# A change to a kernel

A Trainium2 kernel in raw Bass. Each change is traced through the code before it is run; then its result is given, and at the end why.

## The inputs

The reference program's inputs, by name, type and shape:

~~~text
L0_attn_hidden_states: float32 [4, 256, 512]
L0_attn_Wqkv: float32 [512, 544]
L0_attn_Wo: float32 [512, 512]
L0_ffn_qweight_gu: uint32 [64, 2752]
L0_ffn_qzeros_gu: uint32 [4, 344]
L0_ffn_scales_gu: float32 [4, 2752]
L0_ffn_g_idx_gu: int32 [512]
L0_ffn_qweight_down: uint32 [172, 512]
L0_ffn_qzeros_down: uint32 [10, 64]
L0_ffn_scales_down: float32 [10, 512]
L0_ffn_g_idx_down: int32 [1376]
~~~

## The kernel

This version passes the check below. Parts that the changes do not touch are left out, as marked.

~~~python
from contextlib import ExitStack
import numpy as np
import concourse.bass as bass
from concourse import mybir
F32 = mybir.dt.float32
F32R = mybir.dt.float32r
I32 = mybir.dt.int32
U8 = mybir.dt.uint8
BF16 = mybir.dt.bfloat16
ALU = mybir.AluOpType
ACT = mybir.ActivationFunctionType
AX_X = mybir.AxisListType.X
P = 128
EPS = 1e-5
STEP = 32
def alibi_slopes(n):
    cp2 = 2 ** int(np.floor(np.log2(n)))
    base = 2.0 ** (-2.0 ** (-(np.log2(cp2) - 3)))
    return [float(np.float32(v)) for v in base ** np.arange(1, n + 1, dtype=np.float64)]
class Steps:
    def __init__(self, eng, sem, base=0):
        self.eng, self.sem, self.base, self.n = eng, sem, base, 0
    def did(self, ins):
        ins.then_inc(self.sem, 1)
        self.n += 1
    def wait(self):
        self.eng.wait_ge(self.sem, self.base + self.n)
def macaron_block(nc, x_in, w_qkv, w_o, qw_gu, qz_gu, sc_gu, gi_gu, qw_d, qz_d, sc_d, gi_d, out):
    B, S, D = x_in.shape
    T = B * S
    HD = (w_qkv.shape[1] - D) // 2
    NH = D // HD
    F = qw_d.shape[0] * 8
    G_GU, G_D = sc_gu.shape[0], sc_d.shape[0]
    TT = T // P
    KT = D // P
    NJ = (F + P - 1) // P
    HALF = 4 * P
    NHALF = T // HALF
    SEC = (0, 3, 7, NJ)
    SECW = (SEC[1] * P, (SEC[2] - SEC[1]) * P, F - SEC[2] * P)
    NO = NH // 8
    NU = 3 * NO
    NS = NH // 2
    ROWS1 = list(range(SEC[1], NJ)) + list(range(SEC[1]))
    SLOPES = alibi_slopes(NH)
    WPR = F // 8
    assert (D, HD, S, TT % 4, NHALF) == (512, 16, 2 * P, 0, 2)
    def jw(j):
        return min(P, F - j * P)
    x_tiles = x_in.rearrange("b (t p) d -> (b t) p d", p=P)
    out_tiles = out.rearrange("b (t p) d -> (b t) p d", p=P)
    spill = [None] + [nc.dram_tensor(f"gate_up_part{n}", (P, 2 * KT * 2 * SECW[n]), F32, kind="Internal").ap()
                      for n in (1, 2)]
    s_rows = [nc.dram_tensor(f"scale_rows{n}", (G_GU, 2 * w), F32, kind="Internal").ap()
              for n, w in enumerate(SECW)]
    z_rows = [nc.dram_tensor(f"zero_rows{n}", (G_GU, 2 * w // 4), F32, kind="Internal").ap()
              for n, w in enumerate(SECW)]
    q_rows = nc.dram_tensor("q_rows", (B, 2, P, KT * S), F32, kind="Internal").ap()
    slope_rows = nc.dram_tensor("slope_rows", (2, HD, NS * S), F32, kind="Internal").ap()
    d_rows = nc.dram_tensor("down_rows", (G_D, D + D // 4), F32, kind="Internal").ap()
    at = [(nc.sbuf_base + 255) // 256 * 256]
    def place(name, shape, dt, size):
        t = nc.alloc_sbuf_tensor_at(name, shape, dt, offset=at[0])
        n = int(np.prod(shape[1:])) * size
        at[0] += (n + 63) // 64 * 64
        return t
# ... lines 68 to 73 left out
    ident = place("ident", [P, P], F32, 4)
# ... lines 75 to 96 left out
    zs = [place(f"zs{n}", [P, KT, 2, w], U8, 1) for n, w in enumerate(SECW)]
    at[0] = max(at[0], dq_at + 4 * (KT * (D + 9 * HD) + KT * D + KT * S))
    ff_at = at[0] = (at[0] + 255) // 256 * 256
    sil = place("sil", [P, 2, HALF], F32, 4)
    hf = place("hf", [P, 2, HALF], F32, 4)
    hs = place("hs", [P, 2, 2, HALF], F32R, 4)
    tail_at = at[0]
    w_mid = place("w_mid", [P, 2, KT, 2, SECW[1]], F32R, 4)
    w_far = place("w_far", [P, 2, KT, 2, SECW[2]], F32R, 4)
    w_sec = (w_near, w_mid, w_far)
    top = at[0]
    at[0] = ff_at
    zw = place("zw", [64, WPR], I32, 4)
    zi = place("zi", [64, F], I32, 4)
    z8 = place("z8", [64, F], U8, 1)
    assert at[0] <= tail_at
    at[0] = dq_at
    wqkv = place("wqkv", [P, KT, D + 9 * HD], F32, 4)
    wo = place("wo", [P, KT, D], F32, 4)
    xa = place("xa", [P, KT, S], F32, 4)
    assert at[0] <= ff_at
    at[0] = ff_at
    pt_b = place("pt_b", [P, 4, 2, S], F32, 4)
    at_t = place("at_t", [P, 2, KT, S], F32, 4)
    assert at[0] <= tail_at
    qp_a = place("qp_a", [P, NS, S], F32R, 4)
    qst = place("qst", [P, 2, KT, S], F32R, 4)
    kp = place("kp", [P, 3, S], F32R, 4)
    kconst = place("kconst", [P, S], F32, 4)
    vp = place("vp", [P, 3, 2, 2, 2 * HD], F32, 4)
    nm = place("nm", [P, 2, NH], F32, 4)
    two = place("two", [P, 2, S], F32R, 4)
    far_at = tail_at + 2 * KT * 2 * SECW[1] * 4
    assert at[0] <= far_at
# ... lines 131 to 143 left out
    with ctx:
        bank = [ctx.enter_context(nc.psum_tensor(f"bank{n}", [P, 512], F32)) for n in range(6)]
        wide = ctx.enter_context(nc.psum_tensor("bank6_7", [P, 1024], F32))
        bank += [wide[:, 0:512], wide[:, 512:1024]]
        def sem(name):
            return ctx.enter_context(nc.semaphore(name))
# ... lines 150 to 202 left out
        w_zeros = sem("k_weight_gaps_zeroed")
        a_xt = sem("attn_xt_ready")
        a_kv = sem("kv_projected")
        a_khi = sem("k_hi_ready")
# ... lines 207 to 211 left out
        q_out = [sem(f"q_rows_in_dram{b}") for b in range(B)]
        q_in = [sem(f"q_rows_placed{b}") for b in range(B)]
        a_s = sem("scores_done")
        a_max = sem("max_ready")
        a_mt = sem("max_transposed")
        a_mhi = sem("max_hi_ready")
        a_mlo = sem("max_lo_ready")
        m_in = [sem(f"max_rows_placed{b}") for b in range(B)]
        a_st = sem("shifted_scores_t_done")
        a_exp = sem("exp_done")
        a_sel = sem("exp_masked")
        a_near = sem("first_keys_times_v")
        a_pv = sem("all_keys_times_v")
        a_even = sem("even_heads_taken")
        a_odd = sem("odd_heads_added")
        a_sw = sem("sums_swapped")
        a_norm = sem("attn_normed")
        a_y = sem("attn_projected")
        a_x = sem("attn_x_updated")
        stored = sem("out_stored")
        block = ctx.enter_context(nc.Block())
        def tile_no(kind, s, t):
            return {"ffn": 4 * s + t + (8 if s >= 2 else 0), "attn": 8 + 2 * s + t}[kind]
        def jt(s, p):
            return ROWS1[p] if s == 1 else p
        def score_units(b, n):
            if b == 0:
                return [(1, 4 + n)] if 1 <= n < 8 else []
            if b == 1 and n < 9:
                k = 4 * (n // 3) + (0, 2, 3)[n % 3]
                return [(2, k), (2, k + 1)] if n % 3 == 0 else [(2, k)]
            if b == 1:
                return {10: [(3, 0)], 11: [(3, 1), (3, 2)]}.get(n, [])
            return [(3, 3 + n)] if b == 2 and n < 9 else []
        def gate_bank(s, p):
            return bank[4] if s < 2 else bank[0 if (s, p) == (2, 1) else 6]
        def up_bank(s, p):
            return bank[5] if s < 2 else bank[1 if (s, p) == (2, 1) else 7]
        def acc(s, t):
            return bank[t] if s < 2 else bank[(4, 2, 3, 5)[t]]
        def fill_steps(n):
            count = (0, 1, 2, 0, 2, 2, 0, 1, 2, 0, 2, 2, 2)
            return range(sum(count[:n]), sum(count[:n + 1]))
        def ln_bank(b, t):
            return bank[6 + t] if b == 0 else (bank[7 - t] if b == 1 else bank[t])
        def kv_bank(b):
            return bank[6 + b] if b < 2 else bank[0]
        def q_bank(b, h):
            return bank[6 + h] if b == 0 else (bank[7 - h] if b == 1 else bank[1 - h])
        def out_bank(b, t):
            return (bank[1 - t], bank[t], bank[4 + t], bank[t])[b]
        def normed(b):
            return xa if b == B - 1 else at_t[:, (b + 1) % 2, :, :]
        def section(j):
            n = 0 if j < SEC[1] else (1 if j < SEC[2] else 2)
            return n, slice((j - SEC[n]) * P, (j - SEC[n]) * P + jw(j))
        def w_gu(part, kt, gu, j):
            n, cols = section(j)
            return w_sec[n][:, part, kt, gu, cols]
        def gu_weights(part, j):
            n, cols = section(j)
            return w_sec[n][:, part, :, :, cols]
        def gu_product(j):
            return wide[:, 0:8 * jw(j)].rearrange("p (k g n) -> p k g n", k=KT, g=2)
        def d_weights(part, j):
            return w_d[0:jw(j), j, part, :]
        def tr_bank(s, t):
            return (bank[t], bank[6 + t % 2], bank[t % 2], bank[t % 2])[s]
        @block.sync
        def _(sp):
            def load_raw(j):
                if j >= 3:
                    sp.wait_ge(gu_w, j - 2)
                for e in range(2):
                    src = bass.AP(qw_gu.tensor, j * P, [[2 * F, D // 8], [F, 2], [1, jw(j)]])
                    dst = raw[64 * e:64 * e + 64, j % 3, 0:2 * jw(j)].rearrange("p (g n) -> p g n", g=2)
                    sp.dma_start(dst, src).then_inc(raw_in[j % 3], 16)
            def load_raw_d(j):
                if j >= 2:
                    sp.wait_ge(d_w, j - 1)
                src = bass.AP(qw_d.tensor, j * (P // 8) * D, [[D, jw(j) // 8], [0, 8], [1, D]])
                sp.dma_start(raw_d[0:jw(j), j % 2, :], src).then_inc(raw_d_in[j % 2], 16)
            for t in range(4):
                sp.dma_start(x[:, t, :], x_tiles[t]).then_inc(x_in_s[t], 16)
# ... lines 296 to 308 left out
            load_raw_d(1)
            for j in range(3, NJ + 1):
                if j < NJ:
                    load_raw(j)
                load_raw_d(j - 1)
                if j == 4:
                    for t in range(4, TT):
                        sp.dma_start(x[:, t, :], x_tiles[t]).then_inc(x_in_s[4], 16)
            sp.wait_ge(d_lo, NJ)
            sp.wait_ge(gu_lo, NJ)
            qkv_rows = w_qkv.rearrange("(k p) n -> p k n", p=P)
            sp.dma_start(wqkv[:, :, 0:D], qkv_rows[:, :, 0:D]).then_inc(aw_in, 16)
            sp.dma_start(wqkv[:, :, D + 8 * HD:D + 9 * HD], qkv_rows[:, :, D + HD:D + 2 * HD])\
                .then_inc(aw_in, 16)
            for c in (0, 2, 3, 4, 6, 7):
                cols = slice(D + c * HD, D + (c + 1) * HD)
                sp.dma_start(wqkv[:, :, cols], qkv_rows[:, :, D:D + HD]).then_inc(aw_in, 16)
            wo_rows = w_o.rearrange("(m o r) n -> m r o n", m=4, o=NO)
            for m in range(4):
                sp.dma_start(wo[32 * m:32 * m + 32, :, :], wo_rows[m]).then_inc(aw_in, 16)
            for n in (1, 2):
                part = w_sec[n][:, :, :, :, :].bitcast(F32).rearrange("p a k g n -> p (a k g n)")
                sp.dma_start(spill[n], part).then_inc(spilled, 16)
            sp.wait_ge(spilled, 32)
            sp.wait_ge(slopes_wide, 1)
# ... lines 334 to 342 left out
            def constant_rows(b):
                dst = qp[b][:, :, :].bitcast(F32).rearrange("p h q -> p (h q)")
                for s in range(2):
                    sp.dma_start(dst[64 * s + 16:64 * s + 32, :], slope_rows[s]).then_inc(q_in[b], 16)
            def q_to_dram(b, h):
                sp.wait_ge(a_qhi, 2 * b + h + 1)
                sp.wait_ge(a_qlo, 2 * b + h + 1)
                for part in range(2):
                    sp.dma_start(q_rows[b, part, :, 2 * h * S:2 * (h + 1) * S],
                                 qst[:, part, 2 * h:2 * h + 2, :].bitcast(F32).rearrange("p m q -> p (m q)"))\
                        .then_inc(q_out[b], 16)
            def q_to_rows(b, h):
                sp.wait_ge(q_out[b], 64 if b == 1 else 32 * (h + 1))
                dst = qp[b][:, :, :].bitcast(F32).rearrange("p (o m) q -> p o (m q)", o=NO)
                for s in range(2):
                    for row0, part in ((0, 0), (32, 1), (48, 0)):
                        src = bass.AP(q_rows.tensor, ((2 * b + part) * P + HD * s) * KT * S + 2 * h * S,
                                      [[KT * S, HD], [2 * HD * KT * S, NO], [1, 2 * S]])
                        rows = dst[64 * s + row0:64 * s + row0 + HD, :, 2 * h * S:2 * (h + 1) * S]
                        sp.dma_start(rows, src).then_inc(q_in[b], 16)
            constant_rows(0)
            for h in range(2):
# ... lines 365 to 397 left out
        def _(pool):
            st = Steps(pool, pool_step)
            st.did(nc.gpsimd.iota(pid[:, 0:1], [[0, 1]], base=0, channel_multiplier=1))
            nc.gpsimd.memset(gidx[:, KT + NJ - 1:KT + NJ], 0).then_inc(gi_zeroed, 1)
            nc.gpsimd.memset(low4[:, :], 15).then_inc(low4_ok, 1)
            st.did(nc.gpsimd.memset(ident[:, :], 0.0))
            st.did(nc.gpsimd.memset(swap[:, :], 0.0))
            st.did(nc.gpsimd.memset(slope_in[:, :], 0.0))
            nc.gpsimd.memset(hot[:, :], 0.0).then_inc(hot_ok, 1)
            st.wait()
            nc.gpsimd.affine_select(out=ident[:, :], in_=ident[:, :], compare_op=ALU.not_equal, fill=1.0,
# ... lines 409 to 411 left out
            def groups(cols, count):
                g, neg = gidx[:, cols], gneg[:, cols]
                st.did(nc.gpsimd.tensor_scalar(neg, g, 0.0, float(count), ALU.is_lt, ALU.mult))
                st.wait()
                st.did(nc.gpsimd.tensor_tensor(g, neg, g, ALU.add))
                st.wait()
                st.did(nc.gpsimd.tensor_scalar(g, g, float(count - 1), 0.0, ALU.min, ALU.max))
            def group_of(col):
                return bass.IndirectOffsetOnAxis(ap=gidx[:, col:col + 1], axis=0)
            def gather_scales(n, kt):
                s = w_sec[n][:, 0, kt, :, :].rearrange("p g n -> p (g n)").bitcast(F32)
                nc.gpsimd.indirect_dma_start(s, None, s_rows[n], group_of(kt)).then_inc(gathered[n], 16)
            def gather_zeros(n, kt):
                z = zs[n][:, kt, :, :].rearrange("p g n -> p (g n)").bitcast(F32)
                nc.gpsimd.indirect_dma_start(z, None, z_rows[n], group_of(kt)).then_inc(gathered[n], 16)
            def gather_down(j):
                row = bass.IndirectOffsetOnAxis(ap=gidx[0:jw(j), KT + j:KT + j + 1], axis=0)
                dst = w_d[0:jw(j), j, :, :].rearrange("p a n -> p (a n)")[:, 0:D + D // 4].bitcast(F32)
                nc.gpsimd.indirect_dma_start(dst, None, d_rows, row).then_inc(d_gathered[j], 16)
            pool.wait_ge(gi_sel, 2)
            groups(slice(0, KT), G_GU)
# ... lines 433 to 443 left out
            for kt in range(KT):
# ... lines 445 to 447 left out
                gather_zeros(1, kt)
                if kt == 1:
                    pool.wait_ge(d_rows_ok, 32)
                    gather_down(0)
            gather_down(1)
            gather_down(2)
            pool.wait_ge(s_ok[2], 16)
            pool.wait_ge(z_ok[2], 16)
            for kt in range(KT):
                gather_scales(2, kt)
                gather_zeros(2, kt)
            gather_down(3)
            for j in range(4, NJ):
                gather_down(j)
            pool.wait_ge(d_lo, NJ)
            pool.wait_ge(gu_lo, NJ)
            for c in (1, 5):
                nc.gpsimd.memset(wqkv[:, :, D + c * HD:D + (c + 1) * HD], 0.0).then_inc(w_zeros, 1)
            pool.wait_ge(spilled, 32)
            pool.wait_ge(up_ok, NJ + 4)
            pool.wait_ge(slopes_ok, 4)
            nc.gpsimd.tensor_copy(qp_a[:, :, :],
                                  slope_in[:, :].unsqueeze(2).to_broadcast([P, NS, S])).then_inc(slopes_wide, 1)
            steps = kp[:, 2, :]
            st.did(nc.gpsimd.memset(kconst[:, :], 1.0))
            st.wait()
            st.did(nc.gpsimd.affine_select(out=kconst[:, :], in_=kconst[:, :], compare_op=ALU.is_ge, fill=0.0,
                                           base=3 * STEP, pattern=[[1, S]], channel_multiplier=-STEP))
            st.wait()
            nc.gpsimd.affine_select(out=steps, in_=kconst[:, :], compare_op=ALU.is_ge, fill=0.0, base=-2 * STEP - 1,
                                    pattern=[[-1, S]], channel_multiplier=STEP).then_inc(steps_ok, 1)
            pool.wait_ge(steps_ok, 1)
            st.did(nc.gpsimd.iota(kconst[:, :], [[1, S]], base=-P, channel_multiplier=0,
                                  allow_small_or_imprecise_dtypes=True))
            pool.wait_ge(masks_ok, 3)
# ... lines 483 to 487 left out
            st.wait()
            nc.gpsimd.tensor_tensor(kconst[:, :], kconst[:, :], far, ALU.add).then_inc(k_base, 1)
            pool.wait_ge(k_base, 1)
            nc.gpsimd.memset(vp[:, :, :, :, :], 1.0).then_inc(v_ones, 1)
            for b in range(B):
                for n in range(NU):
# ... lines 494 to 503 left out
        def _(act):
            gu3 = sc_gu.rearrange("r (g n) -> r g n", g=2)
            def scale_rows(n, cols, src):
                act.dma_start(s_rows[n].rearrange("r (g n) -> r g n", g=2)[:, :, cols], gu3[:, :, src])\
                    .then_inc(s_ok[n], 16)
# ... lines 509 to 525 left out
            def xt_high(s, t):
                act.wait_ge(tr_ok, tile_no("ffn", s, t) + 1)
                src = tr_bank(s, t)[:, :].rearrange("p (k n) -> p k n", k=KT)
                nc.scalar.copy(xt[:, 0, :, t * P:(t + 1) * P], src).then_inc(xt_hi, 1)
            def gu_high(j):
                act.wait_ge(gu_w, j + 1)
                nc.scalar.copy(gu_weights(0, j), gu_product(j)).then_inc(gu_hi, 1)
            def d_high(j):
                act.wait_ge(d_w, j + 1)
                nc.scalar.copy(d_weights(0, j), wf[0:jw(j), j % 2, :]).then_inc(d_hi, 1)
            def silu(s, p):
                n = NJ * s + p
                act.wait_ge(gate_ok, n + 1)
                if n >= 2:
                    act.wait_ge(h_ok, n - 1)
                if n == 0:
                    for done in z_ok:
                        act.wait_ge(done, 16)
                    act.wait_ge(d_rows_ok, 32)
                nc.scalar.activation(sil[0:jw(jt(s, p)), n % 2, :], gate_bank(s, p)[0:jw(jt(s, p)), :], ACT.Silu)\
                    .then_inc(sil_ok, 1)
            def h_high(s, p):
                n = NJ * s + p
                act.wait_ge(h_ok, n + 1)
                if n >= 2:
                    act.wait_ge(down_ok, n - 1)
                if (s, p) == (2, 1):
                    act.wait_ge(a_y, 2 * (B - 1))
                nc.scalar.copy(hs[0:jw(jt(s, p)), n % 2, 0, :], hf[0:jw(jt(s, p)), n % 2, :]).then_inc(h_hi, 1)
            def x_copy(b, t):
                act.wait_ge(tr_ok, tile_no("attn", b, t) + 1)
                nc.scalar.copy(xa[:, :, t * P:(t + 1) * P],
                               ln_bank(b, t)[:, :].rearrange("p (k n) -> p k n", k=KT)).then_inc(a_xt, 1)
            def k_high(b):
                act.wait_ge(a_kv, b + 1)
                act.wait_ge(a_kp, b)
                if b >= 2:
                    act.wait_ge(m_in[b - 2], 64)
                nc.scalar.copy(two[:, 0, :], kv_bank(b)[:, 0:S]).then_inc(a_khi, 1)
            def q_high(b, h):
                act.wait_ge(a_q, 2 * b + h + 1)
                if b >= 1 and h == 0:
                    act.wait_ge(q_out[b - 1], 64)
                src = q_bank(b, h)[:, :].rearrange("p (m q) -> p m q", m=2)
                nc.scalar.activation(qst[:, 0, 2 * h:2 * h + 2, :], src, ACT.Copy, scale=HD ** -0.5)\
                    .then_inc(a_qhi, 1)
            def max_high(b):
                act.wait_ge(a_mt, b + 1)
                act.wait_ge(a_kp, min(b + 2, B))
                nc.scalar.copy(two[0:NH, 0, :], bank[6][0:NH, 0:S]).then_inc(a_mhi, 1)
            def max_to_rows(b):
                act.wait_ge(a_mhi, b + 1)
                act.wait_ge(a_mlo, b + 1)
                act.wait_ge(q_in[b], 16 * 14)
                for s in range(2):
                    for r in range(2):
                        act.dma_start(qp[b][64 * s + 18 + r:64 * s + 19 + r, :, :].bitcast(F32),
                                      two[s:NH:2, r, :].bitcast(F32)).then_inc(m_in[b], 16)
            def exps(b, n):
                o, u = divmod(n, 3)
                g, e = NO * b + o, NU * b + n
                if u < 2 and g >= 2:
                    act.wait_ge(a_near, g - 1)
                if u == 2 and g >= 1:
                    act.wait_ge(a_pv, g)
                for s in range(2):
                    act.wait_ge(a_st, 2 * e + s + 1)
                    dst = pt[o % 2][:, 2 * u:2 * u + 2, s, :] if u < 2 else pt_far[:, :, s, :]
                    src = bank[4 + s][:, :].rearrange("p (h q) -> p h q", h=2 if u < 2 else 4)
                    nc.scalar.activation(dst, src, ACT.Exp).then_inc(a_exp, 1)
            def even_heads(g):
                act.wait_ge(a_pv, g + 1)
                if g >= 1:
                    act.wait_ge(a_norm, 2 * g)
                    act.wait_ge(a_sw, g)
                for dst, m in ((num, 4), (den, 5)):
                    nc.scalar.activation(dst[:, :], bank[2][:, 0:S], ACT.Copy, scale=pmask[:, m:m + 1])\
                        .then_inc(a_even, 1)
            for t in range(4):
                xt_high(0, t)
            act.wait_ge(z_unpacked[1], 8)
            nc.scalar.copy(z8[0:2 * G_GU, SECW[0]:F], zi[0:2 * G_GU, SECW[0]:F]).then_inc(z_bytes[1], 1)
            act.wait_ge(z_unpacked[2], 8)
            nc.scalar.copy(z8[32:32 + G_D, 0:D], zi[32:32 + G_D, 0:D]).then_inc(z_bytes[2], 1)
            gu_high(0)
            gu_high(1)
# ... lines 612 to 694 left out
        def _(dve):
            st = Steps(dve, dve_step)
            def moments(tiles):
                for t in tiles:
                    st.did(nc.vector.bn_stats(stats[:, t % 4, :], x[:, t, :]))
                st.wait()
                for t in tiles:
                    st.did(nc.vector.bn_aggr(mv[:, t, :], stats[:, t % 4, :]))
            def rstd_seed(half, lo=0, hi=4):
                a, u, y = nwt[:, 0, lo:hi], nwt[:, 1, lo:hi], rstd[:, 4 * half + lo:4 * half + hi]
                st.wait()
                st.did(nc.vector.tensor_scalar(a, mv[:, 4 * half + lo:4 * half + hi, 1], EPS, None, ALU.add))
                st.wait()
                st.did(nc.vector.tensor_scalar(u.bitcast(I32), a.bitcast(I32), 1, None,
                                               ALU.logical_shift_right))
                st.wait()
                st.did(nc.vector.tensor_scalar(y.bitcast(I32), u.bitcast(I32), -1.0, float(0x5f3759df),
                                               ALU.mult, ALU.add))
                st.did(nc.vector.tensor_scalar(a, a, -0.5, None, ALU.mult))
            def rstd_step(half, lo=0, hi=4):
                a, u, y = nwt[:, 0, lo:hi], nwt[:, 1, lo:hi], rstd[:, 4 * half + lo:4 * half + hi]
                st.wait()
                st.did(nc.vector.tensor_tensor(u, y, y, ALU.mult))
                st.wait()
                st.did(nc.vector.tensor_tensor(u, u, a, ALU.mult))
                st.wait()
                st.did(nc.vector.scalar_tensor_tensor(out=y, in0=u, scalar=1.5, in1=y, op0=ALU.add,
                                                      op1=ALU.mult))
            def rstds(half):
                rstd_seed(half)
                for _ in range(3):
                    rstd_step(half)
                st.wait()
            def xn_tile(n, tile, spread=False):
                if n >= 2:
                    dve.wait_ge(tr_ok, n - 1)
                dst, src = xn[:, n % 2, :], x[:, tile, :]
                if spread:
                    dst = dst.rearrange("p (k e r) -> p k e r", k=KT, e=2)
                    src = src.rearrange("p (r k e) -> p k e r", k=KT, e=2)
                nc.vector.tensor_scalar(dst, src, mv[:, tile, 0:1],
                                        rstd[:, tile:tile + 1], ALU.subtract, ALU.mult).then_inc(xn_ok, 1)
            def xt_low(s, t):
                dve.wait_ge(xt_hi, 4 * s + t + 1)
                src = tr_bank(s, t)[:, :].rearrange("p (k n) -> p k n", k=KT)
                nc.vector.tensor_tensor(xt[:, 1, :, t * P:(t + 1) * P], src,
                                        xt[:, 0, :, t * P:(t + 1) * P].bitcast(F32), ALU.subtract)\
                    .then_inc(xt_lo, 1)
            def ffn_xn(s, t):
                xn_tile(tile_no("ffn", s, t), 4 * (s % 2) + t, spread=True)
# ... lines 745 to 760 left out
            def gu_low(j):
                dve.wait_ge(gu_hi, j + 1)
                nc.vector.tensor_tensor(gu_weights(1, j), gu_product(j), gu_weights(0, j).bitcast(F32),
                                        ALU.subtract).then_inc(gu_lo, 1)
# ... lines 765 to 778 left out
            def d_low(j):
                dve.wait_ge(d_hi, j + 1)
                nc.vector.tensor_tensor(d_weights(1, j), wf[0:jw(j), j % 2, :], d_weights(0, j).bitcast(F32),
                                        ALU.subtract).then_inc(d_lo, 1)
            def h_mul(s, p):
                n = NJ * s + p
                dve.wait_ge(up_ok, n + 1)
                dve.wait_ge(sil_ok, n + 1)
                if n >= 2:
                    dve.wait_ge(h_hi, n - 1)
                nc.vector.tensor_tensor(hf[0:jw(jt(s, p)), n % 2, :], sil[0:jw(jt(s, p)), n % 2, :],
                                        up_bank(s, p)[0:jw(jt(s, p)), :], ALU.mult).then_inc(h_ok, 1)
            def h_low(s, p):
                n = NJ * s + p
                dve.wait_ge(h_hi, n + 1)
                nc.vector.tensor_tensor(hs[0:jw(jt(s, p)), n % 2, 1, :], hf[0:jw(jt(s, p)), n % 2, :],
                                        hs[0:jw(jt(s, p)), n % 2, 0, :].bitcast(F32), ALU.subtract)\
                    .then_inc(h_lo, 1)
            def ffn_out(s, tiles=range(4)):
                for t in tiles:
                    dve.wait_ge(*((sum_ok, 3 * s + t + 1) if t < 3 else (down_ok, NJ * (s + 1))))
                    r = x[:, 4 * (s % 2) + t, :]
                    nc.vector.scalar_tensor_tensor(out=r, in0=acc(s, t)[:, :], scalar=0.5, in1=r,
                                                   op0=ALU.mult, op1=ALU.add).then_inc(x_upd, 1)
# ... lines 803 to 808 left out
            def unpack(n, rows, lo, hi):
                z = zi[rows, 8 * lo:8 * hi].rearrange("p (w e) -> p w e", e=8)
                for e in range(8):
                    nc.vector.tensor_scalar(z[:, :, e], zw[rows, lo:hi], 4 * e, 15,
                                            ALU.logical_shift_right, ALU.bitwise_and)\
                        .then_inc(z_unpacked[n], 1)
# ... lines 815 to 897 left out
            def key_steps():
                row, thr, far = pid[:, 1:2], kmask[:, 0:1], kmask[:, 1:2]
                st.did(nc.vector.tensor_scalar(row, pid[:, 0:1], 63, 0, ALU.bitwise_and, ALU.logical_shift_right))
                st.wait()
                st.did(nc.vector.tensor_copy(thr, row))
                st.wait()
                st.did(nc.vector.tensor_scalar(far, thr, 20.0, -1e30, ALU.is_ge, ALU.mult))
                st.did(nc.vector.tensor_scalar(pmask[:, 7:8], thr, 28.0, None, ALU.is_lt))
                st.wait()
                nc.vector.tensor_tensor(far, far, pmask[:, 7:8], ALU.mult).then_inc(masks_ok, 1)
                nc.vector.tensor_scalar(thr, thr, -19.0 - P / STEP, float(STEP), ALU.add, ALU.mult)\
                    .then_inc(masks_ok, 1)
            def slope_table():
                for s in range(2):
                    for h in range(NS):
                        a, m = divmod(h, 4)
                        ins = nc.vector.memset(slope[64 * s:64 * s + 64, 0, h:h + 1], SLOPES[8 * m + 2 * a + s])
                        ins.then_inc(slopes_set, 1)
                dve.wait_ge(slopes_set, NH)
                for row0 in (0, 64):
# ... lines 918 to 927 left out
            def tables():
                dve.wait_ge(consts, 1)
                dve.wait_ge(causal_f, 1)
                st.did(nc.vector.tensor_copy(ident_b[:, :], ident[:, :]))
                st.did(nc.vector.tensor_copy(causal[:, :], swap[:, :]))
                st.wait()
                to, of = (t[:, :].rearrange("p (i u d) -> p i u d", u=2, d=HD) for t in (swap, ident))
                for u in range(2):
                    nc.vector.tensor_copy(to[:, :, u, :], of[:, :, 1 - u, :]).then_inc(tables_ok, 1)
            def maxima(b, k):
                o, u = divmod(k, 3)
                e = NU * b + k
                if k == 0 and b >= 1:
                    dve.wait_ge(a_mt, b)
                h0, heads = (4 * o, 4) if u == 0 else (4 * o + 2 * u - 2, 2)
                for s in range(2):
                    dve.wait_ge(a_s, 2 * e + s + 1)
                    nc.vector.tensor_reduce(nm[:, min(u, 1), 2 * h0 + s:2 * (h0 + heads) + s - 1:2],
                                            bank[6 + s][:, :].rearrange("p (h n) -> p h n", h=heads),
                                            AX_X, ALU.max, negate=True).then_inc(a_max, 1)
            def max_low(b):
                dve.wait_ge(a_mhi, b + 1)
                nc.vector.tensor_tensor(two[0:NH, 1, :], bank[6][0:NH, 0:S], two[0:NH, 0, :].bitcast(F32),
                                        ALU.subtract).then_inc(a_mlo, 1)
            def q_low(b, h):
                dve.wait_ge(a_qhi, 2 * b + h + 1)
                src = q_bank(b, h)[:, :].rearrange("p (m q) -> p m q", m=2)
                nc.vector.scalar_tensor_tensor(out=qst[:, 1, 2 * h:2 * h + 2, :], in0=src, scalar=HD ** -0.5,
                                               in1=qst[:, 0, 2 * h:2 * h + 2, :].bitcast(F32),
                                               op0=ALU.mult, op1=ALU.subtract).then_inc(a_qlo, 1)
            def k_low(b):
                if b == 0:
                    dve.wait_ge(k_base, 1)
                    dve.wait_ge(v_ones, 1)
                if b == 3:
                    dve.wait_ge(a_st, 2 * NU)
                    dve.wait_ge(a_pv, NO)
                if b == 2:
                    dve.wait_ge(slopes_out, 16 * 10)
                dve.wait_ge(a_khi, b + 1)
                rest = two[:, 1, :].bitcast(F32)
                src = kv_bank(b)
                st.did(nc.vector.scalar_tensor_tensor(out=rest, in0=src[:, 0:S], scalar=pmask[:, 1:2],
                                                      in1=kconst[:, :], op0=ALU.mult, op1=ALU.add))
                for u in range(2):
                    nc.vector.tensor_copy(vp[:, b % 3, :, u, u * HD:(u + 1) * HD],
                                          src[:, S:S + 2 * HD].rearrange("p (t d) -> p t d", t=2))\
                        .then_inc(a_vp, 1)
                st.wait()
                nc.vector.scalar_tensor_tensor(out=kp[:, b % 3, :], in0=two[:, 0, :].bitcast(F32),
                                               scalar=pmask[:, 0:1], in1=rest, op0=ALU.mult, op1=ALU.add)\
                    .then_inc(a_kp, 1)
            def odd_heads(g):
                dve.wait_ge(a_even, 2 * g + 2)
                for dst, m in ((num, 5), (den, 4)):
                    nc.vector.scalar_tensor_tensor(out=dst[:, :], in0=bank[2][:, S:2 * S],
                                                   scalar=pmask[:, m:m + 1], in1=dst[:, :],
                                                   op0=ALU.mult, op1=ALU.add).then_inc(a_odd, 1)
            def normalise(g, half):
                b, o = divmod(g, NO)
                if half == 0:
                    dve.wait_ge(a_sw, g + 1)
                    if b >= 2:
                        dve.wait_ge(a_y, 2 * (b - 1))
                cols = slice(half * P, half * P + P)
                ps = bank[3][:, (g % 2) * S + half * P:(g % 2) * S + half * P + P]
                st.did(nc.vector.reciprocal(den[:, cols], ps))
                st.wait()
                nc.vector.tensor_tensor(normed(b)[:, o, cols], num[:, cols], den[:, cols], ALU.mult)\
                    .then_inc(a_norm, 1)
            def attn_out(b, t):
                dve.wait_ge(a_y, 2 * b + t + 1)
                r = x[:, 2 * b + t, :]
                nc.vector.tensor_tensor(r, r, out_bank(b, t)[:, :], ALU.add).then_inc(a_x, 1)
            for j in range(NJ):
                def units(slot):
                    k = 4 * (j - 6) + slot - 3
                    if 0 <= k < NU:
                        maxima(0, k)
                    if j == NJ - 1:
                        maxima(1, slot)
# ... lines 1009 to 1047 left out
            for _ in range(3):
                rstd_step(1, 0, 2)
            st.wait()
            for t in range(2):
                xn_tile(tile_no("attn", 2, t), 4 + t)
            maxima(1, 4)
            ffn_out(1, range(2, 4))
            def between(b, n):
                if (b, n) in ((0, 4), (0, 6), (0, 11)):
                    q_low(2 + (n == 11), int(n == 6))
                if (b, n) == (1, 2):
                    q_low(3, 1)
                if (b, n) in ((0, 2), (1, 3)):
                    k_low(b + 2)
                if b == 0:
                    if n == 2:
                        dve.wait_ge(x_upd, 8)
                        moments(range(6, 8))
                        rstd_seed(1, 2, 4)
                    if n in (3, 4, 5):
                        rstd_step(1, 2, 4)
                    if n == 5:
                        st.wait()
                        xn_tile(tile_no("attn", 3, 0), 6)
                        xn_tile(tile_no("attn", 3, 1), 7)
# ... lines 1073 to 1150 left out
        def _(pe):
            def transposes(n, ps):
                pe.wait_ge(xn_ok, n + 1)
                for k in range(KT):
                    ins = nc.tensor.transpose(ps[:, k * P:(k + 1) * P], xn[:, n % 2, k * P:(k + 1) * P],
                                              ident[:, :])
                ins.then_inc(tr_ok, 1)
            def ffn_transposes(s, t):
                if s == 1 and t == 0:
                    pe.wait_ge(gu_lo, NJ)
                if s == 2 and t == 0:
                    pe.wait_ge(a_x, 4)
                if s >= 1 and t >= 2:
                    pe.wait_ge(xt_lo, 4 * s + t - 1)
                transposes(tile_no("ffn", s, t), tr_bank(s, t))
            PARTS = ((0, 0), (1, 0), (0, 1))
            def gate_up(s, p, gu, steps=range(KT)):
                n, j = NJ * s + p, jt(s, p)
                if p == 0 and gu == 0 and steps[0] == 0:
                    pe.wait_ge(xt_hi, 4 * (s + 1))
                    pe.wait_ge(xt_lo, 4 * (s + 1))
                if s == 2 and j >= SEC[1] and gu == 0:
                    pe.wait_ge(refilled[j - SEC[1]], 16)
                if s == 2 and p == 0:
                    pe.wait_ge(a_mlo, B)
                elif s == 2 and p == 2:
                    pe.wait_ge(*((sil_ok, n - 1) if gu == 0 else (h_ok, n - 1)))
                elif n >= 1 and (s, p) != (2, 1):
                    pe.wait_ge(*((sil_ok, n) if gu == 0 else (h_ok, n)))
                ps = (gate_bank, up_bank)[gu](s, p)
                for k in steps:
                    if s == 0 and gu == 0 and k == 0:
                        pe.wait_ge(gu_hi, j + 1)
                        pe.wait_ge(gu_lo, j + 1)
                    for q, (a, b) in enumerate(PARTS):
                        ins = nc.tensor.matmul(ps[0:jw(j), :], w_gu(a, k, gu, j), xt[:, b, k, :],
                                               start=(k == 0 and q == 0), stop=(k == KT - 1 and q == 2))
                if steps[-1] == KT - 1:
                    ins.then_inc((gate_ok, up_ok)[gu], 1)
            def fill(n):
                for step in fill_steps(n):
                    p, gu = divmod(step // KT, 2)
                    gate_up(2, p, gu, range(step % KT, step % KT + 1))
            def down(s, p, tiles=range(4)):
                n, j = NJ * s + p, jt(s, p)
                pe.wait_ge(h_hi, n + 1)
                pe.wait_ge(h_lo, n + 1)
                if s == 0:
                    pe.wait_ge(d_hi, j + 1)
                    pe.wait_ge(d_lo, j + 1)
                if s in (1, 3) and p == 0:
                    pe.wait_ge(x_upd, 4 * s)
                if s == 2 and p == 0:
                    pe.wait_ge(a_norm, 2 * NO * B)
                for t in tiles:
                    if s == 2 and p == 0 and t in (0, 3):
                        pe.wait_ge(a_x, 5 + t // 3)
                    for q, (a, b) in enumerate(PARTS):
                        ins = nc.tensor.matmul(acc(s, t)[:, :], hs[0:jw(j), n % 2, a, t * P:(t + 1) * P],
                                               w_d[0:jw(j), j, b, :],
                                               start=(p == 0 and q == 0), stop=(p == NJ - 1 and q == 2))
                    if p == NJ - 1 and t < 3:
                        ins.then_inc(sum_ok, 1)
                if tiles[-1] == 3:
                    ins.then_inc(down_ok, 1)
            def project_kv(b):
                pe.wait_ge(a_xt, 2 * b + 2)
                pe.wait_ge(*((a_qlo, 1), (a_qlo, 3), (a_xt, 6), (a_qlo, 8))[b])
                ps = kv_bank(b)
                for k in range(KT):
                    nc.tensor.matmul(ps[:, 0:S], wqkv[:, k, D:D + 8 * HD], xa[:, k, :], start=(k == 0),
                                     stop=(k == KT - 1))
                for kt in range(2):
                    for k in range(KT):
                        ins = nc.tensor.matmul(ps[:, S + kt * HD:S + (kt + 1) * HD],
                                               xa[:, k, kt * P:(kt + 1) * P],
                                               wqkv[:, k, D + 8 * HD:D + 9 * HD],
                                               start=(k == 0), stop=(k == KT - 1))
                ins.then_inc(a_kv, 1)
            def project_q(b, h, steps=range(8)):
                if steps[0] == 0:
                    pe.wait_ge(a_xt, 2 * b + 2)
                    if h == 1 and b in (1, 2):
                        pe.wait_ge(a_kp, 2 * b - 1)
                        pe.wait_ge(a_vp, 4 * b - 2)
                for n in steps:
                    m, k = divmod(n, KT)
                    ins = nc.tensor.matmul(q_bank(b, h)[:, m * S:(m + 1) * S],
                                           wqkv[:, k, (2 * h + m) * P:(2 * h + m + 1) * P], xa[:, k, :],
                                           start=(k == 0), stop=(k == KT - 1))
                if steps[-1] == 7:
                    ins.then_inc(a_q, 1)
            def scores(b, k):
                o, u = divmod(k, 3)
# ... lines 1245 to 1262 left out
                for i in range(heads):
                    for s in range(2):
# ... lines 1265 to 1271 left out
                        if i == heads - 1:
                            ins.then_inc(a_s, 1)
            def max_transposes(b):
                pe.wait_ge(a_max, 2 * NU * (b + 1))
                for t in range(2):
                    ins = nc.tensor.transpose(bank[6][0:NH, t * P:(t + 1) * P], nm[:, t, :], ident[:, :])
                ins.then_inc(a_mt, 1)
            def shifted_scores(b, n):
                o, u = divmod(n, 3)
# ... lines 1281 to 1296 left out
            def near_values(g):
# ... lines 1298 to 1303 left out
                for u in range(2):
                    for i in range(4):
                        ins = nc.tensor.matmul(bank[2][32 * i:32 * i + 32, u * S:(u + 1) * S],
                                               vp[:, b % 3, 0, u, :], pt[o % 2][:, i, u, :],
                                               start=(u == 0), stop=False, skip_group_check=True)
                ins.then_inc(a_near, 1)
            def far_values(g):
                b, o = divmod(g, NO)
                pe.wait_ge(a_sel, 3 * g + 3)
                for u in range(2):
                    for i in range(4):
                        ins = nc.tensor.matmul(bank[2][32 * i:32 * i + 32, u * S + P:(u + 1) * S],
                                               vp[:, b % 3, 1, u, :], pt_far[:, i, u, :],
                                               start=False, stop=True, skip_group_check=True)
                ins.then_inc(a_pv, 1)
            def swap_sums(g):
                pe.wait_ge(a_odd, 2 * g + 2)
                if g >= 2:
                    pe.wait_ge(a_norm, 2 * (g - 1))
                nc.tensor.matmul(bank[3][:, (g % 2) * S:(g % 2) * S + S], swap[:, :], den[:, :], start=True,
                                 stop=True).then_inc(a_sw, 1)
            def project_out(b, t, steps):
                pe.wait_ge(a_norm, 2 * (NO * b + steps[-1]) + t + 1)
                for k in steps:
                    ins = nc.tensor.matmul(out_bank(b, t)[:, :], normed(b)[:, k, t * P:(t + 1) * P],
                                           wo[:, k, :], start=(k == 0), stop=(k == KT - 1))
                if steps[-1] == KT - 1:
                    ins.then_inc(a_y, 1)
            def between(b, n):
                if (b, n) in ((0, 1), (0, 7)):
                    if n == 1:
                        pe.wait_ge(x_upd, 6)
                    else:
                        pe.wait_ge(a_qlo, 6)
                    for t in range(2):
                        transposes(tile_no("attn", 2 + (n == 7), t), ln_bank(2, t))
                if b == 0 and n in (3, 4, 5, 6):
                    h, half = divmod(n - 3, 2)
                    project_q(2, h, range(4 * half, 4 * half + 4))
                if (b, n) in ((0, 8), (0, 10), (1, 0), (1, 2)):
                    h, half = b, int(n in (10, 2))
                    project_q(3, h, range(4 * half, 4 * half + 4))
                if (b, n) in ((0, 2), (1, 3)):
                    project_kv(b + 2)
                if b in (1, 2):
                    for q, step in enumerate(range(4, 12) if b == 1 else (1, 2, 4, 5, 6, 7, 8, 8)):
                        if step == n:
                            t, k = divmod(q, 4)
                            if k == 0 and b == 1:
                                pe.wait_ge(*((a_kp, 4) if t else (a_qlo, 7)))
                                pe.wait_ge(a_vp, 8 * t)
                            if k == 0 and b == 2:
                                pe.wait_ge(a_x, 2)
                            project_out(b - 1, t, range(k, k + 1))
                if (b, n) in ((B - 2, NU - 1), (B - 1, 0)):
                    for t in range(2):
                        ffn_transposes(2, 2 * (b - B + 2) + t)
# ... lines 1361 to 1380 left out
            for j in range(NJ):
                def unit(slot):
                    k = 4 * (j - 6) + slot - 3
                    if 0 <= k < NU:
                        scores(0, k)
                    if j == NJ - 1:
                        scores(1, slot)
                gate_up(1, j, 0)
                if j == 2:
                    pe.wait_ge(xt_lo, 8)
                    for t in range(2):
                        transposes(tile_no("attn", 0, t), ln_bank(0, t))
                if j == 3:
                    pe.wait_ge(aw_in, 16 * 12)
                    pe.wait_ge(w_zeros, 2)
                    project_q(0, 0)
                    project_q(0, 1)
                if j == 4:
                    project_kv(0)
                    pe.wait_ge(a_qlo, 2)
                    transposes(tile_no("attn", 1, 0), ln_bank(1, 0))
                if j == 5:
                    project_q(1, 0)
                if j == 6:
                    project_kv(1)
                unit(0)
                gate_up(1, j, 1)
                unit(1)
                if j >= 1:
                    down(1, j - 1, range(2))
                    unit(2)
                    if j == NJ - 1:
                        down(1, j, range(2))
                        unit(3)
                    down(1, j - 1, range(2, 4))
                if j == 4:
                    pe.wait_ge(a_kp, 1)
                    pe.wait_ge(a_vp, 2)
                    transposes(tile_no("attn", 1, 1), ln_bank(1, 1))
                if j == 5:
# ... lines 1421 to 1481 left out
_INS = ["L0_attn_hidden_states", "L0_attn_Wqkv", "L0_attn_Wo", "L0_ffn_qweight_gu", "L0_ffn_qzeros_gu",
        "L0_ffn_scales_gu", "L0_ffn_g_idx_gu", "L0_ffn_qweight_down", "L0_ffn_qzeros_down",
        "L0_ffn_scales_down", "L0_ffn_g_idx_down"]
def kernel(**inputs):
# ... lines 1486 to 1489 left out
    for name in _INS:
# ... lines 1491 to 1494 left out
        args.append(nc.dram_tensor(f"in_{name}", a.shape, mybir.dt.from_np(a.dtype), kind="ExternalInput").ap())
    shape = inputs["L0_attn_hidden_states"].shape
    out = nc.dram_tensor("out", shape, F32, kind="ExternalOutput").ap()
# ... lines 1498 to 1501 left out
~~~

## The check

Each version is built for the chip and then run in the instruction-level simulator with its race detector on. The run must end, and the outputs must be finite and agree with the reference within bounds. A version can fail by a data race, a semaphore race, a deadlock, NaN or inf, wrong values, a read of memory that it has not written, or a refusal by the build. The simulator fills memory that was never written with NaN and refuses most reads of bytes that still belong to an earlier tile. The race detector takes semaphore waits and drains, with what follows from them, as order. Queue order serves between TensorE's matmuls and transposes, except in the row-tile case below; on another engine it does not order a compute instruction's write after an earlier compute instruction's read, whatever the distance. It also counts as data races, when nothing orders them, two engines on one PSUM bank and 32-partition quadrant, reads included; two matmuls from different row tiles of one tiling mode into one bank and quadrant; and two Pool instructions in which different Q7 cores both read or both write the same 16 partitions, the cores being counted from each operand's start partition. A wait on an engine's compute instruction covers its earlier compute instructions. Most reads of SBUF or PSUM bytes last written under another tensor's name are refused, padding included.

## Change 1, to the kernel above

~~~diff
--- before.py
+++ after.py
@@ -111,7 +111,7 @@
     z8 = place("z8", [64, F], U8, 1)
     assert at[0] <= tail_at
     at[0] = dq_at
-    wqkv = place("wqkv", [P, KT, D + 9 * HD], F32, 4)
+    wqkv = place("wqkv", [P, KT, D + 8 * HD], F32, 4)
     wo = place("wo", [P, KT, D], F32, 4)
     xa = place("xa", [P, KT, S], F32, 4)
     assert at[0] <= ff_at
@@ -221,6 +221,8 @@
         a_exp = sem("exp_done")
         a_sel = sem("exp_masked")
         a_near = sem("first_keys_times_v")
+        a_vt = sem("v_rows_copied")
+        a_vtr = sem("v_transposed")
         a_pv = sem("all_keys_times_v")
         a_even = sem("even_heads_taken")
         a_odd = sem("odd_heads_added")
@@ -318,7 +320,7 @@
             sp.wait_ge(gu_lo, NJ)
             qkv_rows = w_qkv.rearrange("(k p) n -> p k n", p=P)
             sp.dma_start(wqkv[:, :, 0:D], qkv_rows[:, :, 0:D]).then_inc(aw_in, 16)
-            sp.dma_start(wqkv[:, :, D + 8 * HD:D + 9 * HD], qkv_rows[:, :, D + HD:D + 2 * HD])\
+            sp.dma_start(wqkv[:, :, D + HD:D + 2 * HD], qkv_rows[:, :, D + HD:D + 2 * HD])\
                 .then_inc(aw_in, 16)
             for c in (0, 2, 3, 4, 6, 7):
                 cols = slice(D + c * HD, D + (c + 1) * HD)
@@ -461,8 +463,7 @@
                 gather_down(j)
             pool.wait_ge(d_lo, NJ)
             pool.wait_ge(gu_lo, NJ)
-            for c in (1, 5):
-                nc.gpsimd.memset(wqkv[:, :, D + c * HD:D + (c + 1) * HD], 0.0).then_inc(w_zeros, 1)
+            nc.gpsimd.memset(wqkv[:, :, D + 5 * HD:D + 6 * HD], 0.0).then_inc(w_zeros, 1)
             pool.wait_ge(spilled, 32)
             pool.wait_ge(up_ok, NJ + 4)
             pool.wait_ge(slopes_ok, 4)
@@ -561,6 +562,7 @@
                 act.wait_ge(a_kp, b)
                 if b >= 2:
                     act.wait_ge(m_in[b - 2], 64)
+                nc.scalar.copy(two[0:32, 1, :].bitcast(F32), kv_bank(b)[0:32, 0:S]).then_inc(a_vt, 1)
                 nc.scalar.copy(two[:, 0, :], kv_bank(b)[:, 0:S]).then_inc(a_khi, 1)
             def q_high(b, h):
                 act.wait_ge(a_q, 2 * b + h + 1)
@@ -965,13 +967,14 @@
                 if b == 2:
                     dve.wait_ge(slopes_out, 16 * 10)
                 dve.wait_ge(a_khi, b + 1)
+                dve.wait_ge(a_vtr, b + 1)
                 rest = two[:, 1, :].bitcast(F32)
                 src = kv_bank(b)
                 st.did(nc.vector.scalar_tensor_tensor(out=rest, in0=src[:, 0:S], scalar=pmask[:, 1:2],
                                                       in1=kconst[:, :], op0=ALU.mult, op1=ALU.add))
                 for u in range(2):
                     nc.vector.tensor_copy(vp[:, b % 3, :, u, u * HD:(u + 1) * HD],
-                                          src[:, S:S + 2 * HD].rearrange("p (t d) -> p t d", t=2))\
+                                          src[:, S:S + 4 * HD].rearrange("p (t d) -> p t d", t=2)[:, :, HD:])\
                         .then_inc(a_vp, 1)
                 st.wait()
                 nc.vector.scalar_tensor_tensor(out=kp[:, b % 3, :], in0=two[:, 0, :].bitcast(F32),
@@ -1057,7 +1060,7 @@
                     q_low(2 + (n == 11), int(n == 6))
                 if (b, n) == (1, 2):
                     q_low(3, 1)
-                if (b, n) in ((0, 2), (1, 3)):
+                if (b, n) in ((0, 3), (1, 4)):
                     k_low(b + 2)
                 if b == 0:
                     if n == 2:
@@ -1218,15 +1221,15 @@
                 pe.wait_ge(*((a_qlo, 1), (a_qlo, 3), (a_xt, 6), (a_qlo, 8))[b])
                 ps = kv_bank(b)
                 for k in range(KT):
-                    nc.tensor.matmul(ps[:, 0:S], wqkv[:, k, D:D + 8 * HD], xa[:, k, :], start=(k == 0),
-                                     stop=(k == KT - 1))
+                    ins = nc.tensor.matmul(ps[:, 0:S], wqkv[:, k, D:D + 8 * HD], xa[:, k, :], start=(k == 0),
+                                           stop=(k == KT - 1))
+                ins.then_inc(a_kv, 1)
+            def v_transposes(b):
+                pe.wait_ge(a_vt, b + 1)
                 for kt in range(2):
-                    for k in range(KT):
-                        ins = nc.tensor.matmul(ps[:, S + kt * HD:S + (kt + 1) * HD],
-                                               xa[:, k, kt * P:(kt + 1) * P],
-                                               wqkv[:, k, D + 8 * HD:D + 9 * HD],
-                                               start=(k == 0), stop=(k == KT - 1))
-                ins.then_inc(a_kv, 1)
+                    ins = nc.tensor.transpose(kv_bank(b)[:, S + 2 * kt * HD:S + 2 * (kt + 1) * HD],
+                                              two[0:32, 1, kt * P:(kt + 1) * P].bitcast(F32), ident[0:32, 0:32])
+                ins.then_inc(a_vtr, 1)
             def project_q(b, h, steps=range(8)):
                 if steps[0] == 0:
                     pe.wait_ge(a_xt, 2 * b + 2)
@@ -1345,6 +1348,8 @@
                     project_q(3, h, range(4 * half, 4 * half + 4))
                 if (b, n) in ((0, 2), (1, 3)):
                     project_kv(b + 2)
+                if (b, n) in ((0, 3), (1, 4)):
+                    v_transposes(b + 2)
                 if b in (1, 2):
                     for q, step in enumerate(range(4, 12) if b == 1 else (1, 2, 4, 5, 6, 7, 8, 8)):
                         if step == n:
@@ -1392,7 +1397,7 @@
                         transposes(tile_no("attn", 0, t), ln_bank(0, t))
                 if j == 3:
                     pe.wait_ge(aw_in, 16 * 12)
-                    pe.wait_ge(w_zeros, 2)
+                    pe.wait_ge(w_zeros, 1)
                     project_q(0, 0)
                     project_q(0, 1)
                 if j == 4:
@@ -1405,6 +1410,8 @@
                     project_kv(1)
                 unit(0)
                 gate_up(1, j, 1)
+                if j in (4, 6):
+                    v_transposes(j // 2 - 2)
                 unit(1)
                 if j >= 1:
                     down(1, j - 1, range(2))
~~~

### Trace

1. Hunks in order.
- `wqkv` shrinks from 656 to 640 columns; `wo` and `xa` move down.
- New semaphores `a_vt`, `a_vtr`.
- The V weights land in gap c=1, columns 528:544.
- Pool zeroes only gap c=5; `w_zeros` reaches 1.
- `k_high`: a new ScalarE copy of `kv_bank(b)[0:32, 0:S]` into `two[0:32, 1, :].bitcast(F32)`, incrementing `a_vt`.
- `k_low`: waits `a_vtr >= b+1`; the `vp` copies read bank columns 256:320.
- VectorE `between`: `k_low(2)`, `k_low(3)` move from n=2, 3 to n=3, 4.
- `project_kv` keeps the 128-column matmul; `v_transposes` writes bank columns 256:320.
- PE `between` calls `v_transposes(2)` at (0,3) and `v_transposes(3)` at (1,4).
- `w_zeros` wait becomes 1.
- `v_transposes(0)`, `(1)` follow `gate_up(1, j, 1)` at j=4, 6.

2. Layout and counts. `wqkv` loses 4·16·4 = 256 bytes per partition. The reservation on line 98 still uses `9 * HD`, so `ff_at` stays and `assert at[0] <= ff_at` holds. `aw_in`: 1+1+6+4 = 12 DMAs, equal to `16 * 12`. One memset gives `w_zeros` = 1, equal to the new wait. Columns 512:640 are all written: c=0,2,3,4,6,7 by K, c=1 by V, c=5 by zeros.

3. Values of V. Bank partitions 16:32 now hold Vᵀ. The copy takes rows 0:32, Kᵀ then Vᵀ. Transpose kt writes [128, 32] at columns 256+32·kt: kt=0 gives 256:288, kt=1 gives 288:320. `src[:, S:S + 4 * HD]` with t=2 has d=32, and `[:, :, HD:]` picks 272:288 and 304:320, the V halves. The shape [128, 2, 16] matches `vp[:, b % 3, :, u, u*HD:(u+1)*HD]`.

4. Do the V rows leak into `kp`? `rest = src * pmask[:, 1:2] + kconst` and `kp = two0 * pmask[:, 0:1] + rest`. Rows 16:32 were zero, so `kp` there was `kconst` whatever the masks held. Now both mask columns have to be 0 on rows 16:32. `partition_masks` is left out, so this stays open.

5. Is the new operand legal? `two` is declared F32R. The new copy writes plane 1 as F32 and the transpose reads it as F32 with the F32 `ident[0:32, 0:32]`; the output is fp32 in PSUM within one bank, operands start at partition 0. The Trainium skill, PSUM page, allows 4-byte transpose output. Whether a TensorE read of an F32 view of an F32R tensor is refused, the Trainium skill does not say. The bytes are written under the name `two` before the read, ordered by `a_vt`.

6. Write into `two[0:32, 1]` after earlier readers. Plane 1 is read by the `kp` instruction of `k_low(b-1)`, closed by `act.wait_ge(a_kp, b)`. It is read by the `max_to_rows` DMAs; `m_in[b-2] >= 64` closes those for b=2, 3. `max_low(b')` writes it before those DMAs, and `max_high(b')` waits `a_kp >= min(b'+2, 4)`: `max_high(1)` follows `k_low(2)`, `max_high(2)` follows `k_low(3)`. VectorE's write of `rest` follows the transposes' read through `a_vtr`. All closed.

7. Bank conflict in `k_high`. The two ScalarE instructions, in order:
- copy 1 reads `kv_bank(b)[0:32, 0:S]`, `.then_inc(a_vt, 1)`;
- copy 2 reads `kv_bank(b)[:, 0:S]`, all four quadrants, `.then_inc(a_khi, 1)`.

`v_transposes(b)` has one wait, `pe.wait_ge(a_vt, b + 1)`, and then writes `kv_bank(b)[:, 256:320]` on all 128 partitions. The wait covers copy 1 and ScalarE's earlier instructions, not copy 2. Copy 2 was issued after waits on `a_kv`, `a_kp`, `m_in` only, none of which follows the transposes. The columns are disjoint, but the Trainium skill, PSUM page, states that two engines on one bank and quadrant collide at different addresses too, and the check counts that as a data race. The question is whether some earlier PE wait already implies `a_khi >= b+1`.

8. Trip b=0, j=4, bank 6. PE order: `gate_up(1,4,0)`, `project_kv(0)`, wait `a_qlo >= 2`, transposes into `ln_bank(1,0)` = bank 7 (wait `xn_ok`), `unit(0)` with k = −11, nothing, `gate_up(1,4,1)`, `v_transposes(0)`. In `gate_up(1,4,1)`, n = NJ+4 and the wait is `h_ok >= NJ+4`, met by `h_mul(1,3)`. That instruction needs `sil_ok >= NJ+4` from `silu(1,3)` and `h_hi >= NJ+2` from `h_high(1,1)`. `a_qlo >= 2` needs `q_high(0,1)`. `silu(1,3)` depends only on `gate_up(1,3,0)`, a whole trip before `project_kv(0)`. Ordering would need `k_high(0)` placed ahead of `silu(1,3)` on ScalarE, or a VectorE wait on `a_khi` ahead of `h_mul(1,3)`. The only printed wait on `a_khi` is in `k_low`, which now also waits `a_vtr`, so `k_low(0)` ahead of `h_mul(1,3)` would deadlock rather than order. `k_high(0)` ahead of `silu(1,3)`: `project_kv(0)` needs no `silu(1,3)`... correction follows.

9. Correction: `gate_up(1,4,0)` waits `sil_ok >= NJ+4`, that is `silu(1,3)`, and precedes `project_kv(0)`, which `k_high(0)` awaits through `a_kv`. So `silu(1,3)` must come before `k_high(0)`, and that route gives no order. The ScalarE and VectorE loop orders are left out (612 to 694, 1009 to 1047). A remaining route is a VectorE wait, before `h_mul(1,3)` or `q_low(0,1)`, on a ScalarE instruction placed after `k_high(0)`. `xn_ok` from `xn_tile` waits only `tr_ok`. No printed wait supplies the route. On the printed lines copy 2 and the transposes on bank 6 are unordered.

10. Trip b=1, j=6, bank 7. `project_kv(1)`, `unit(0)` with k = −3, nothing, `gate_up(1,6,1)` waiting `h_ok >= NJ+6` from `h_mul(1,5)`, then `v_transposes(1)`. Same gap. For b=2, 3 (bank 0) a whole attention unit lies between; waits on `a_exp` in left-out lines might order those. Also at (0,3), `project_q(2, 0)` writes `q_bank(2,0)` = bank 1, and `project_q(2,1)` at n=5 into bank 0 waits `a_kp >= 3`, `a_vp >= 6`, met by `k_low(2)` at n=3.

11. Deadlock at b=0? `k_low(0)` blocks VectorE until `v_transposes(0)`, which needs `h_mul(1,3)`. If `k_low(0)` stood before `h_mul(1,3)` there would be a cycle. The order is left out. `pe.wait_ge(a_kp, 1)` at the end of j=4 comes after `v_transposes(0)`, so that wait is reachable. For b=3, `k_low(3)` at n=4 precedes the PE wait `a_kp >= 4` at step 8.

12. Removed block and bits. The V matmuls carried `a_kv`; the increment now sits on the last K matmul, and the Trainium skill, TensorE page, states that matmuls complete in program order. Counts stay one per b. No accumulation group is open in `kv_bank(b)` when the transposes write; VectorE reads the bank after both `a_khi` and `a_vtr`.

13. Weighing. The PSUM bank conflict of steps 7 to 10, ScalarE's second copy against the TensorE transposes on bank 6 at b=0, is unordered on the printed lines and is met before any output. A build refusal (step 5), a deadlock (step 11) and wrong keys (step 4) rest on unseen lines or unknown builder behaviour and rank lower. The forecast is a data race.

Verdict before the run: it fails with a data race (chance of passing: 7 in 100).

### Result

The version failed with a data race.

~~~text
PsumBankConflict: PSUM bank conflict (core 0): PE WRITE(bank6_7) and the earlier Activation READ(bank6_7) both use PSUM bank 6, partitions 0-31, and nothing orders them: the earlier instruction is Activation instruction #80 and engine PE is only synchronized with Activation instructions through #79.
Prior Instruction I-785 : ACT TensorCopy out=[dt.float32r@two_98_set:[[512, 128], [1, 256]]] in=[dt.float32@bank6_7_set:[[1024, 128], [1, 256]]]  update:S[k_hi_ready]++1
Current Instruction I-3546 :  PE Matmult wait:S[v_rows_copied]>=1 out=[dt.float32@bank6_7_set+256:[[1024, 128], [1, 32]]] in=[dt.float32@ident_54_set:[[128, 32], [1, 32]], dt.float32@two_98_set+256:[[512, 32], [1, 128]]] start_tensor_calc=True stop_tensor_calc=True is_transpose=True tile_size=(32, 128) tile_position=(0, 0) 
~~~

## Trying a fix

Step 7 found it: Activation instruction #80, updating `k_hi_ready`, is copy 2 in `k_high`, while PE's `v_rows_copied` wait reaches only #79, copy 1. `v_transposes` must also wait for `a_khi`; its output at `bank6_7_set+256` is in bank 6. This one wait mends every call.

~~~diff
--- before.py
+++ after.py
@@ -1227,4 +1227,5 @@
             def v_transposes(b):
                 pe.wait_ge(a_vt, b + 1)
+                pe.wait_ge(a_khi, b + 1)
                 for kt in range(2):
                     ins = nc.tensor.transpose(kv_bank(b)[:, S + 2 * kt * HD:S + 2 * (kt + 1) * HD],
~~~

Each `k_high(b)` increments `a_khi` once, so `b + 1` counts copy 2 of that block and orders both ScalarE reads before the transposes, on banks 6, 7 and 0 alike. No wait stands between the two copies, so the added wait brings no new cycle, and no memory is added. What remains is step 4, the masks on rows 16:32, and the left-out order around the moved `k_low` calls, which could hide wrong values or a deadlock. Chance of passing: 77 in 100.

The patched version passed the check.

The run confirms the added wait at b=0, where the message fell; it was not run on a chip. The patch cures the fault: the transposes now follow both reads of the bank. It gives up the overlap of copy 2 with the transposes, which was the fault itself. Replacing the `a_vt` wait by the `a_khi` wait should also serve, but was not run.

## Why change 1 failed

The rule is in the Trainium skill, "PSUM — Partial Sum Buffer": two engines may not use one bank and 32-partition quadrant at once. In the original kernel the V matmuls came before the `a_kv` increment that `k_high` awaits, so they preceded its read.

A chip would suffer when the two overlap: that page reports a `PSUM_COLLISION` error, status 1004, and mostly wrong data for the reader, here the high part of K (not run on a chip).

The trace in hindsight. Step 7 decided it, naming both instructions; step 8 placed them on bank 6 at b=0.

Two statements in step 8 are false. "`silu(1,3)` depends only on `gate_up(1,3,0)`": it also waits `h_ok >= NJ+2`, from `h_mul(1,1)`, though this changes nothing, since `gate_up(1,2,1)` has already awaited that count on PE before `gate_up(1,3,0)`. "`project_kv(0)` needs no `silu(1,3)`": it follows `gate_up(1,4,0)`, which waits `sil_ok >= NJ+4`, as step 9 corrected. Step 8's list after "Ordering would need" is also too short: it omits `k_high(0)` placed ahead of `q_high(0,1)`, which the wait `a_qlo >= 2` would carry; step 9 adds that route.

Steps 4, 9, 10 and 11 rested on left-out lines. The message settles step 9: no hidden route orders copy 2. The patched version adds only this ordering and passes, so the mask leak (step 4), the build refusal (step 5) and the deadlock (step 11) do not occur under the check. Whether b=1, 2, 3 also raced is not shown by the runs.

To carry over. When a change adds an access to a PSUM bank, check that it is ordered, before or after, with every access by another engine to that bank and 32-partition quadrant. A wait on the instruction that produced its input need not cover the others, and disjoint columns give no protection.
